# A change to a kernel

A Trainium2 kernel in raw Bass. Each change is traced through the code before it is run; then its result is given, and at the end why.

## The inputs

From the reference program:

~~~python
kernel_name = 'mk_prb_d1_jaxref_r4_a5c8c1'
~~~

The reference program's inputs, by name, type and shape:

~~~text
L0_attn_x: float32 [8, 1024, 256]
L0_attn_Wq: float32 [256, 1024]
L0_attn_bq: float32 [1024]
L0_attn_Wkv: float32 [256, 256]
L0_attn_bkv: float32 [256]
L0_attn_Wo: float32 [1024, 256]
L0_ffn_W_r: float32 [256, 256]
L0_ffn_W_k: float32 [256, 256]
L0_ffn_W_v: float32 [256, 256]
L0_ffn_mu_r: float32 [256]
L0_ffn_mu_k: float32 [256]
~~~

## The kernel

This version passes the check below. Parts that the changes do not touch are left out, as marked.

~~~python
import concourse.bass as bass
from concourse import mybir
from contextlib import ExitStack
B, T, E = 8, 1024, 256
H, D = 8, 128
P = 128
CT = E // P
CHUNK = 256
TPC = CHUNK // P
# ... lines 10 to 45 stand in the diff
    G_BANK[u] = (k + 1) % 3
G_ORDER = [(0, u) for it in range(LEAD, STEPS) for u in FILL[it]]
for lead in range(LEAD):
    G_ORDER += [(0, u) for u in FILL[STEPS + lead]] + [(1, u) for u in FILL[lead]]
G_FIRST = [(None, u) for u in START] + [(0, u) for lead in range(LEAD) for u in FILL[lead]]
def used_before(order, k):
    bank = G_BANK.get(order[k][1], 0)
    for back in range(1, len(order)):
        if G_BANK.get(order[k - back][1], 0) == bank:
            return k - back, order[k - back]
    return None
def t_banks(s):
    n = s // H + 1
# ... lines 59 to 64 stand in the diff
    x_v = x_d.rearrange("b (c t p) e -> (b c) p t e", t=TPC, p=P)
    out_v = out_d.rearrange("b (n p) e -> (b n) p e", p=P)
    with ExitStack() as ctx:
        def sb(name, shape, dt=F):
            return ctx.enter_context(nc.sbuf_tensor(name, shape, dt))
        def pb(name, shape):
            return ctx.enter_context(nc.psum_tensor(name, shape, F))
        def sem(name):
            return ctx.enter_context(nc.semaphore(name))
        wq = [sb(f"wq{i}", [P, CT, H * D], R) for i in range(2)]
        wkv = [sb(f"wkv{i}", [P, CT, 2 * D], R) for i in range(2)]
        wo = [sb(f"wo{i}", [P, H, E], R) for i in range(2)]
        wr = [sb(f"wr{i}", [P, CT, E], R) for i in range(2)]
        wk = [sb(f"wk{i}", [P, CT, E], R) for i in range(2)]
        wv = [sb(f"wv{i}", [P, CT, E], R) for i in range(2)]
        bq = sb("bq", [P, H])
        mu = sb("mu", [P, 4])
        omu = sb("omu", [P, 4])
        bkv = sb("bkv", [P, 2 * D])
# ... lines 84 to 94 stand in the diff
        vare = sb("vare", [P, TPC])
# ... lines 96 to 102 stand in the diff
        ka = sb("ka", [P, CT, CHUNK])
# ... lines 104 to 112 stand in the diff
        pT = [pb(f"pT{i}", [P, 512]) for i in range(2)]
        pO = pb("pO", [P, 512])
        pG = pb("pG", [P, 512])
        x_loaded = [sem(f"x_loaded{c}") for c in range(NC)]
        mu_loaded = sem("mu_loaded")
        k_terms_loaded = sem("k_terms_loaded")
        q_terms_loaded = sem("q_terms_loaded")
        omu_ready = sem("omu_ready")
        NAMES = ("wkv", "wq0", "wq1", "wk", "wr", "wv", "wo0", "wo1")
        w_loaded = {name: sem(f"{name}_loaded") for name in NAMES}
# ... lines 123 to 128 stand in the diff
        var_ready = sem("var_ready")
        rstd_ready = sem("rstd_ready")
        xn_ready = sem("xn_ready")
        xnt_ready = sem("xnt_ready")
        xnt_zero = sem("xnt_zero")
        xt_ready = sem("xt_ready")
        kv_ready = sem("kv_ready")
        kt_hi = sem("kt_hi")
        kt_ready = sem("kt_ready")
        v_hi = sem("v_hi")
        v_ready = sem("v_ready")
        q_sum = sem("q_sum")
        q_hi = sem("q_hi")
        q_ready = sem("q_ready")
# ... lines 143 to 156 left out
        masked = sem("masked")
        exp_done = sem("exp_done")
        rec_ready = sem("rec_ready")
        normed = sem("normed")
        t_filled = sem("t_filled")
        t_hi = sem("t_hi")
        t_lo = sem("t_lo")
        pv_done = sem("pv_done")
        o_hi = sem("o_hi")
        o_lo = sem("o_lo")
        dve_passed = sem("dve_passed")
        pool_passed = sem("pool_passed")
        STAGE = {"wq0": X[:, 0:CT, 0:H * D // 2],
                 "wq1": X[:, 0:CT, H * D // 2:H * D],
                 "wkv": X[:, 2, 0:CT * 2 * D].rearrange("p (t n) -> p t n", t=CT),
                 "wk": X[:, 3, 0:CT * E].rearrange("p (t n) -> p t n", t=CT),
                 "wr": X[:, 2:2 + CT, T - E:T],
                 "wv": gate[:, :, :],
                 "wo0": X[:, 0:H // 2, E:2 * E],
                 "wo1": X[:, 0:H // 2, 2 * E:3 * E]}
        W = {"wq0": [w[:, :, 0:H * D // 2] for w in wq], "wq1": [w[:, :, H * D // 2:H * D] for w in wq],
             "wkv": wkv, "wk": wk, "wr": wr, "wv": wv,
# ... lines 179 to 184 stand in the diff
            k = G_BANK.get(u, 0)
            return pS[k - 1][:, 1, :] if k else pG[:, :]
        block = ctx.enter_context(nc.Block())
        @block.sync
        def _(sp):
            sp.dma_start(xtok[:, 0, :, :], x_v[0, :, :, :]).then_inc(x_loaded[0], 16)
            def load(name, src):
                sp.dma_start(STAGE[name], src.rearrange("(t p) n -> p t n", p=P)).then_inc(w_loaded[name], 16)
            load("wkv", wkv_d)
            load("wq0", wq_d[:, 0:H * D // 2])
            sp.dma_start(kpos[:, :, :], petok_d.rearrange("(n p) d -> p n d", p=P)).then_inc(k_terms_loaded, 16)
            load("wk", wk_d)
            load("wq1", wq_d[:, H * D // 2:H * D])
# ... lines 198 to 204 left out
            for i, name in enumerate(("wo0", "wo1")):
                sp.dma_start(STAGE[name], wo_v[:, i * H // 2:(i + 1) * H // 2, :]).then_inc(w_loaded[name], 16)
            def store(b, c, t):
                sp.wait_ge(out_ready, b * NT + c * TPC + t + 1)
                sp.dma_start(out_v[bass.ds(b * NT + c * TPC + t, 1), :, :].rearrange("a p e -> (a p) e"),
                             xtok[:, c, t, :]).then_inc(stored[c], 16)
            with sp.Fori(0, B) as b:
                for c in range(NC):
                    for t in range(TPC):
                        store(b, c, t)
                    sp.wait_ge(stored[c], (b + 1) * (16 * TPC))
# ... lines 216 to 218 left out
            for c in range(NC):
                sp.wait_ge(stored[c], 16 * TPC * B)
                sp.wait_ge(x_loaded[c], 16 * (B + 1))
        @block.gpsimd
        def _(pool):
            nc.gpsimd.memset(ident[:, :], 0.0).then_inc(consts, 1)
            nc.gpsimd.memset(half[:, :], -0.5).then_inc(consts, 1)
            nc.gpsimd.memset(mask[:, :], 0.0).then_inc(consts, 1)
# ... lines 227 to 235 stand in the diff
            def split_xt(n, slot):
                pool.wait_ge(xnt_ready, n + 1)
                nc.gpsimd.tensor_tensor(xt[1][:, slot, :, :], xnt[:, slot, :, 1:CHUNK + 1],
                                        xt[0][:, slot, :, :].bitcast(F), ALU.subtract).then_inc(xt_ready, 1)
# ... lines 240 to 281 stand in the diff
                        split_xt(chunk_no(b, c), c % 2)
                    elif kind == "KV" and c < NC:
                        split_v(chunk_no(b, c), c)
                    elif kind == "Q":
                        split_q(chunk_no(b, c), c % 2, p, 0)
            inv_std(0)
            split_xt(0, 0)
            pool.wait_ge(k_terms_loaded, 32)
            nc.gpsimd.tensor_tensor(kpos[:, :, :], kpos[:, :, :],
                                    bkv[:, 0:D].rearrange("p (a n) -> p a n", a=1).broadcast_to((P, NT, D)),
# ... lines 292 to 298 stand in the diff
                turn(0, it)
            with pool.Fori(0, B) as b:
                for it in range(LEAD, STEPS):
                    turn(b, it)
                for it in range(LEAD):
                    turn(b, STEPS + it)
                    turn(b + 1, it)
        @block.scalar
        def _(act):
# ... lines 308 to 311 left out
            def weight_hi(name, tiles):
                act.wait_ge(w_loaded[name], 16)
                nc.scalar.copy(W[name][0][:, tiles, :], STAGE[name][:, tiles, :]).then_inc(w_hi[name], 1)
            def xt_out(b, c):
                n = chunk_no(b, c)
                slot = c % 2
                act.wait_ge(filled["XT"], n + 1)
                g = g_bank("XT", c, 0).rearrange("p (t n) -> p t n", t=CT)
                if c % NC:
                    nc.scalar.copy(xnt[:, slot, :, 0:1], xnt[:, 1 - slot, :, CHUNK:CHUNK + 1])
                nc.scalar.copy(xt[0][:, slot, :, :], g)
                nc.scalar.copy(xnt[:, slot, :, 1:CHUNK + 1], g).then_inc(xnt_ready, 1)
            def kt_out(b, c):
                act.wait_ge(filled["KT"], chunk_no(b, c) + 1)
                k0 = (c % NC) * CHUNK
                nc.scalar.activation(kt[0][:, k0:k0 + CHUNK], g_bank("KT", c, 0)[:, 0:CHUNK], ACT.Copy, scale=-1.0
                                     ).then_inc(kt_hi, 1)
# ... lines 329 to 338 stand in the diff
                for t in range(CT):
                    m = (1 - which) * CT + t
                    nc.scalar.activation(mix[:, t, :], xnt[:, slot, t, 0:CHUNK], ACT.Copy,
                                         scale=omu[:, m:m + 1]).then_inc(prev_ready, 1)
            def mix_out(n, which):
# ... lines 344 to 358 stand in the diff
                    for m, (k, nk) in enumerate(t_banks(s)):
                        u = T_FIRST[s] + m
                        act.wait_ge(t_filled, b * T_BODY + u + 1)
# ... lines 362 to 374 stand in the diff
                    elif kind == "KT":
                        if c == NC:
                            act.wait_ge(s_filled, (b + 1) * STEPS)
                        kt_out(b, c)
                    elif kind == "KV" and c < NC:
                        v_out(b, c)
                    elif kind == "FK":
                        act.wait_ge(filled["FK"], b * NC + c + 1)
# ... lines 383 to 386 left out
                    elif kind == "FR":
                        act.wait_ge(filled["FR"], b * NC + c + 1)
                        nc.scalar.activation(gate[:, :, :], g_bank(kind, c, p).rearrange("p (t n) -> p t n", t=TPC),
                                             ACT.Tanh, scale=0.5).then_inc(tanh_ready, 1)
                    elif kind == "Q":
                        q_out(b, c, p)
                c, i = it // PER, it % PER
                if it < STEPS:
                    if i == 0:
                        mix_before(chunk_no(b, c), c % 2, 1)
                    if i == MIX_AT - 1:
                        act.wait_ge(xnt_ready, chunk_no(b, c + 1) + 1)
                        if c == NC - 1:
                            act.wait_ge(xnt_zero, b + 2)
# ... lines 401 to 413 stand in the diff
            xt_out(None, 0)
            act.wait_ge(xnt_ready, 1)
            act.wait_ge(xnt_zero, 1)
            act.wait_ge(omu_ready, 1)
            mix_before(0, 0, 0)
            weight_hi("wq0", slice(0, CT))
            weight_hi("wq1", slice(0, CT))
            kt_out(None, 0)
# ... lines 422 to 428 stand in the diff
                if it in LATE:
                    weight_hi(*LATE[it])
            with act.Fori(0, B) as b:
                for it in range(LEAD, STEPS):
                    turn(b, it)
                for it in range(LEAD):
# ... lines 435 to 437 left out
        def _(dve):
            def norm_stats(n, slot, b):
                dve.wait_ge(x_loaded[slot], 16 if b is None else 16 * ((b + 1) if slot else (b + 2)))
                for t in range(TPC):
                    nc.vector.bn_stats(stats[:, t, :], xtok[:, slot, t, :]).then_inc(bn_done, 1)
                dve.wait_ge(bn_done, n * 2 * TPC + TPC)
                dve.sem_inc(dve_passed, 1)
                for t in range(TPC):
                    nc.vector.bn_aggr(mv[:, t, :], stats[:, t, :]).then_inc(bn_done, 1)
                dve.wait_ge(bn_done, n * 2 * TPC + 2 * TPC)
                nc.vector.tensor_scalar_add(vare[:, :], mv[:, :, 1], EPS).then_inc(var_ready, 1)
            def norm_apply(n, slot):
                dve.wait_ge(rstd_ready, n + 1)
                for t in range(TPC):
                    nc.vector.tensor_scalar(xn[:, t, :], xtok[:, slot, t, :], mv[:, t, 0:1], rstd[:, t:t + 1],
                                            ALU.subtract, ALU.mult).then_inc(xn_ready, 1)
            def kv_out(b, c):
                n = chunk_no(b, c)
# ... lines 456 to 464 stand in the diff
                dve.wait_ge(kt_hi, chunk_no(b, c) + 1)
                k0 = (c % NC) * CHUNK
                nc.vector.scalar_tensor_tensor(kt[1][:, k0:k0 + CHUNK], g_bank("KT", c, 0)[:, 0:CHUNK], -1.0,
                                               kt[0][:, k0:k0 + CHUNK].bitcast(F), ALU.mult, ALU.subtract
                                               ).then_inc(kt_ready, 1)
            def q_out(b, c, p):
                n = chunk_no(b, c)
                dve.wait_ge(filled["Q"], chunk_no(b, c) * PAIRS + p + 1)
                if b is not None or p > 1:
                    dve.wait_ge(q_ready, 2 * (n * PAIRS + p - 1))
                t0 = (c % NC) * CHUNK
                for i in range(2):
                    h = 2 * p + i
                    nc.vector.scalar_tensor_tensor(qtmp[:, p % 2, i, :],
                                                   g_bank("Q", c, p)[:, i * CHUNK:(i + 1) * CHUNK], bq[:, h:h + 1],
                                                   pet[:, t0:t0 + CHUNK], ALU.add, ALU.add).then_inc(q_sum, 1)
            def token_mix(n, slot, which):
                n = 2 * n + which
                x_now = xnt[:, slot, :, 1:CHUNK + 1]
                dve.wait_ge(prev_ready, n * CT + CT)
                for t in range(CT):
                    m = (1 - which) * CT + t
                    nc.vector.scalar_tensor_tensor(mix[:, t, :], x_now[:, t, :], mu[:, m:m + 1], mix[:, t, :],
                                                   ALU.mult, ALU.add).then_inc(mix_ready, 1)
# ... lines 489 to 491 left out
            def weight_lo(name, tiles, done=1):
                dve.wait_ge(w_hi[name], done)
                nc.vector.tensor_tensor(W[name][1][:, tiles, :], STAGE[name][:, tiles, :],
                                        W[name][0][:, tiles, :].bitcast(F), ALU.subtract).then_inc(w_lo[name], 1)
            weight_lo("wkv", slice(0, CT))
            dve.wait_ge(mu_loaded, 16)
            nc.vector.tensor_scalar(omu[:, :], mu[:, :], -1.0, 1.0, ALU.mult, ALU.add).then_inc(omu_ready, 1)
            weight_lo("wq0", slice(0, CT))
            weight_lo("wq1", slice(0, CT))
            dve.wait_ge(kpos_ready, 1)
            kv_out(None, 0)
            token_mix(0, 0, 0)
            kt_out(None, 0)
            dve.wait_ge(q_terms_loaded, 32)
            q_out(None, 0, 0)
# ... lines 507 to 523 stand in the diff
                    for m, (k, nk) in enumerate(t_banks(s)):
                        u = T_FIRST[s] + m
                        dve.wait_ge(t_hi, b * T_BODY + u + 1)
                        nc.vector.tensor_tensor(pt[1][:, (s // 2) % 2, k:k + nk, half_q],
# ... lines 528 to 533 stand in the diff
                        if c == NC:
                            nc.vector.memset(xnt[:, 0, :, 0:1], 0.0).then_inc(xnt_zero, 1)
                    elif kind == "KV":
                        kv_out(b, c)
                    elif kind == "KT":
                        kt_out(b, c)
                    elif kind == "Q":
                        q_out(b, c, p)
                    elif kind == "FV":
                        dve.wait_ge(tanh_ready, n + 1)
                        dve.wait_ge(filled["FV"], n + 1)
                        nc.vector.scalar_tensor_tensor(gate[:, :, :], gate[:, :, :], 1.0,
                                                       g_bank(kind, c, p).rearrange("p (t n) -> p t n", t=TPC),
                                                       ALU.add, ALU.mult).then_inc(gated_ready, 1)
                        dve.wait_ge(gated_ready, n + 1)
                        nc.vector.scalar_tensor_tensor(xtok[:, c, :, :], gate[:, :, :], 0.5, xtok[:, c, :, :],
                                                       ALU.mult, ALU.add).then_inc(mixed, 1)
                    elif kind == "WO":
                        dve.wait_ge(mixed, n + 1)
                        dve.wait_ge(filled["WO"], b * NT + c * TPC + p + 1)
                        nc.vector.tensor_tensor(xtok[:, c, p, :], g_bank(kind, c, p)[:, 0:E], xtok[:, c, p, :], ALU.add
                                                ).then_inc(out_ready, 1)
# ... lines 556 to 568 stand in the diff
                        token_mix(n, (c + 1) % 2, 0)
# ... lines 570 to 599 stand in the diff
                    name, tiles = LATE[it]
                    weight_lo(name, tiles, len([x for i, x in LATE.items() if i <= it and x[0] == name]))
            with dve.Fori(0, B) as b:
                for it in range(LEAD, STEPS):
                    turn(b, it)
                for it in range(LEAD):
# ... lines 606 to 608 left out
        def _(pe):
            PASSES = ((0, 0), (0, 1), (1, 0))
            def product(out, terms, start=True):
                n = len(terms) * len(PASSES)
                k = 0
                for a, m in terms:
                    for i, j in PASSES:
                        last = nc.tensor.matmul(out, a[i], m[j], start=start and k == 0, stop=k == n - 1)
                        k += 1
                return last
            def wait_emptied(b, u):
                kind, c, p = u
                n = chunk_no(b, c)
                if kind == "XT":
                    pe.wait_ge(xnt_ready, n + 1)
                elif kind == "KV":
                    pe.wait_ge(kv_ready, 2 * n + 2)
                elif kind == "KT":
                    pe.wait_ge(kt_ready, n + 1)
                elif kind == "Q":
                    pe.wait_ge(q_sum, (n * PAIRS + p) * 2 + 2)
                elif kind == "FK":
                    pe.wait_ge(relu_ready, n + 1)
                elif kind == "FR":
                    pe.wait_ge(tanh_ready, n + 1)
                elif kind == "FV":
                    pe.wait_ge(gated_ready, n + 1)
                else:
                    pe.wait_ge(out_ready, b * NT + c * TPC + p + 1)
            def fill(b, u, row, place):
                kind, c, p = u
                out = g_bank(kind, c, p)
                if row is None:
# ... lines 642 to 650 left out
                slot = c % 2
                if kind == "XT":
                    pe.wait_ge(xn_ready, n * TPC + TPC)
                    for ct in range(CT):
                        for t in range(TPC):
                            o = ct * CHUNK + t * P
                            last = nc.tensor.transpose(out[:, o:o + P], xn[:, t, ct * P:(ct + 1) * P], ident[:, :])
                elif kind == "KV":
                    pe.wait_ge(xt_ready, n + 1)
                    for t in range(TPC):
                        last = product(out[:, t * 2 * D:(t + 1) * 2 * D],
                                       [([x[:, slot, ct, t * P:(t + 1) * P] for x in xt],
                                         [w[:, ct, :] for w in wkv]) for ct in range(CT)])
# ... lines 664 to 670 stand in the diff
                        last = product(out[:, i * CHUNK:(i + 1) * CHUNK],
                                       [([w[:, ct, h * D:(h + 1) * D] for w in wq],
                                         [x[:, slot, ct, :] for x in xt]) for ct in range(CT)])
                elif kind == "FK":
                    pe.wait_ge(mix_split, (b * NC + c) * 2 + 1)
                    for j in range(CT):
                        last = product(out[:, j * CHUNK:(j + 1) * CHUNK],
                                       [([w[:, ct, j * P:(j + 1) * P] for w in wk],
                                         [m[:, ct, :] for m in mh]) for ct in range(CT)])
                elif kind == "FR":
                    pe.wait_ge(mix_split, (b * NC + c) * 2 + 2)
                    for t in range(TPC):
                        last = product(out[:, t * E:(t + 1) * E],
                                       [([m[:, ct, t * P:(t + 1) * P] for m in mh],
                                         [w[:, ct, :] for w in wr]) for ct in range(CT)])
                elif kind == "FV":
                    pe.wait_ge(ka_split, b * NC + c + 1)
                    for t in range(TPC):
                        last = product(out[:, t * E:(t + 1) * E],
                                       [([m[:, ct, t * P:(t + 1) * P] for m in kh],
                                         [w[:, ct, :] for w in wv]) for ct in range(CT)])
                elif kind == "WO":
                    pe.wait_ge(o_lo, (b * NT + c * TPC + p + 1) * PAIRS)
                    last = product(out[:, 0:E], [([o[:, h, :] for o in ot], [w[:, h, :] for w in wo])
                                                for h in range(H)])
                last.then_inc(filled[kind], 1)
            def turn(b, it, row=None, place=0):
                first_row = isinstance(b, int)
                first = it - PV_LAG
                if 0 <= first < STEPS and first % 2 == 0:
                    pair = first // 2
                    nk = first // H + 1
                    if first % PER == 0:
                        pe.wait_ge(v_ready, b * NC + first // PER + 1)
                    if pair or not first_row:
                        pe.wait_ge(o_lo, b * (STEPS // 2) + pair)
                    pe.wait_ge(t_lo, b * T_BODY + T_FIRST[first + 2])
                    last = product(pO[:, 0:2 * P],
                                   [([x[:, k, :] for x in v], [x[:, pair % 2, k, :] for x in pt])
                                    for k in range(nk)])
# ... lines 711 to 738 stand in the diff
                        wait_emptied(b, [u for it in range(SHARED) for u in FILL[it]
                                         if G_BANK[u] == s - SHARED + 1][-1])
                    halves = 1 if qi < 4 else 2
# ... lines 742 to 751 stand in the diff
                if u[0] == "Q" and u[2] % 2 == 0:
                    pe.wait_ge(w_lo[f"wq{u[2] // 2}"], 1)
                fill(None, u, None, 0)
            pe.wait_ge(w_lo["wk"], 1)
            for it in range(LEAD):
                if ("FR", 0, 0) in FILL[it]:
# ... lines 758 to 762 left out
            with pe.Fori(0, B) as b:
                for it in range(LEAD, STEPS):
                    turn(b, it, b, 0)
                for it in range(LEAD):
                    turn(b, STEPS + it, b, 0)
                    turn(b + 1, it, b, 1)
def _positions():
    import numpy as np
    pos = np.arange(T, dtype=np.float32)[:, None]
    inv = np.exp(np.float32(-np.log(10000.0)) * np.arange(0, D, 2, dtype=np.float32) / np.float32(D))
    ang = (pos * inv.astype(np.float32)[None, :]).astype(np.float32)
    pe = np.zeros((T, D), np.float32)
# ... lines 775 to 777 left out
def kernel(L0_attn_x, L0_attn_Wq, L0_attn_bq, L0_attn_Wkv, L0_attn_bkv, L0_attn_Wo, L0_ffn_W_r, L0_ffn_W_k,
           L0_ffn_W_v, L0_ffn_mu_r, L0_ffn_mu_k):
    import numpy as np
    import concourse.bacc as bacc
    from concourse.bass_utils import run_bass_kernel_spmd
    pe = _positions()
    arrays = {
# ... lines 785 to 788 left out
        "wr": np.asarray(L0_ffn_W_r).T,
        "wk": np.asarray(L0_ffn_W_k).T,
        "wv": np.asarray(L0_ffn_W_v).T,
        "bq": np.asarray(L0_attn_bq).reshape(H, D).T,
        "bkv": np.tile(np.asarray(L0_attn_bkv)[None, :], (P, 1)),
        "mu": np.concatenate([np.asarray(L0_ffn_mu_r).reshape(CT, P), np.asarray(L0_ffn_mu_k).reshape(CT, P)]).T,
        "pet": pe.T,
# ... lines 796 to 802 stand in the diff
    build(nc, *args, out)
    r = run_bass_kernel_spmd(nc, [{name + "_dram": a for name, a in arrays.items()}], core_ids=[0])
    return r.results[0]["out_dram"]
~~~

## The check

Each version is built for the chip and then run in the instruction-level simulator with its race detector on. The run must end, and the outputs must be finite and agree with the reference within bounds. A version can fail by a data race, a semaphore race, a deadlock, NaN or inf, wrong values, a read of memory that it has not written, or a refusal by the build. The simulator fills memory that was never written with NaN and refuses most reads of bytes that still belong to an earlier tile.

## Change 1, to the kernel above

~~~diff
--- before.py
+++ after.py
@@ -10,36 +10,39 @@
 NC = T // CHUNK
 NT = T // P
 PAIRS = H // 2
+SUB = P // H
 STEPS = NT * H
 SCALE = float(D) ** -0.5
 EPS = 1e-5
 MASKED = 1e30
 HUGE = 3e38
-T_LAG = 3
-PV_LAG = 6
-XBUF = 4
+T_LAG = 5
+PV_LAG = 8
+XBUF = 5
+NARROW = 4
 MIX_AT = 12
-LEAD = 7
+LEAD = 9
 LAST_IT = STEPS + LEAD
 PER = TPC * H
 def fillers():
     at = {it: [] for it in range(LAST_IT)}
     for c in range(NC):
-        turns = {2: ("FK", c, 0), 4: ("Q", c, 3), 7: ("XT", c + 1, 0), 8: ("FV", c, 0),
-                 9: ("KV", c + 1, 0), 10: ("Q", c + 1, 0), 11: ("KT", c + 1, 0), 12: ("Q", c + 1, 1),
-                 13: ("WO", c, 0), 14: ("Q", c + 1, 2)}
+        turns = {1: ("FK", c, 0), 4: ("FR", c, 0), 5: ("XT", c + 1, 0), 6: ("FV", c, 0),
+                 7: ("KV", c + 1, 0), 8: ("Q", c + 1, 0), 9: ("KT", c + 1, 0), 10: ("Q", c + 1, 1),
+                 11: ("Q", c + 1, 2), 13: ("Q", c + 1, 3), 15: ("WO", c, 0)}
         if c == NC - 1:
-            turns = {2: ("FK", c, 0), 4: ("Q", c, 3), 7: ("XT", c + 1, 0), 8: ("FV", c, 0),
-                     9: ("KV", c + 1, 0), 11: ("Q", c + 1, 0), 12: ("Q", c + 1, 1), 13: ("WO", c, 0),
-                     14: ("Q", c + 1, 2), 15: ("KT", c + 1, 0)}
+            turns = {i: u for i, u in turns.items() if u[0] not in ("KT", "WO")} | {14: ("WO", c, 0), 15: ("KT", c + 1, 0)}
         for i, u in sorted(turns.items()):
             at[c * PER + i].append(u)
-        at[c * PER + PER + 5].append(("WO", c, 1))
     for c in range(NC):
-        at[c * PER + 6].append(("FR", c, 0))
+        at[c * PER + PER + 7].append(("WO", c, 1))
     return at
 FILL = fillers()
-START = [("XT", 0, 0), ("KV", 0, 0), ("KT", 0, 0)] + [("Q", 0, p) for p in range(PAIRS - 1)]
+START = [("XT", 0, 0), ("KV", 0, 0), ("KT", 0, 0)] + [("Q", 0, p) for p in range(PAIRS)]
+def slot_of(s):
+    return XBUF + s if s < NARROW else (s - NARROW) % XBUF
+def width(s):
+    return s // H * P + (s % H + 1) * SUB
 SHARED = NT // 2 * H
 G_BANK = {u: k % 3 for k, u in enumerate(START)}
 for k, u in enumerate([u for it in range(SHARED) for u in FILL[it]]):
@@ -59,6 +62,8 @@
     return [(k, min(4, n - k)) for k in range(0, n, 4)]
 T_FIRST = [sum(len(t_banks(r)) for r in range(s)) for s in range(STEPS + 1)]
 T_BODY = T_FIRST[STEPS]
+N_FIRST = [sum(1 if r % H == H - 1 else 2 for r in range(s)) for s in range(STEPS + 1)]
+N_BODY = N_FIRST[STEPS]
 def build(nc, x_d, wq_d, wkv_d, wo_d, wr_d, wk_d, wv_d, bq_d, bkv_d, mu_d, pet_d, petok_d, out_d):
     F, R = mybir.dt.float32, mybir.dt.float32r
     ALU, ACT = mybir.AluOpType, mybir.ActivationFunctionType
@@ -84,11 +89,13 @@
         kpos = sb("kpos", [P, NT, D])
         pet = sb("pet", [P, T])
         mask = sb("mask", [P, T])
+        steps_of = sb("steps_of", [P, H, SUB])
         ident = sb("ident", [P, P])
         kt = [sb(f"kt{i}", [P, T], R) for i in range(2)]
         v = [sb(f"v{i}", [P, NT, D], R) for i in range(2)]
         xtok = sb("xtok", [P, NC, TPC, E])
         xn = sb("xn", [P, TPC, E])
+        kv = sb("kv", [P, TPC, 2 * D])
         stats = sb("stats", [P, TPC, 6])
         mv = sb("mv", [P, TPC, 2])
         rstd = sb("rstd", [P, TPC])
@@ -96,7 +103,7 @@
         half = sb("half", [P, TPC])
         xnt = sb("xnt", [P, 2, CT, CHUNK + 1])
         xt = [sb(f"xt{i}", [P, 2, CT, CHUNK], R) for i in range(2)]
-        qt = [sb(f"qt{i}", [P, 2, H, CHUNK], R) for i in range(2)]
+        qt = [sb(f"qt{i}", [P, 2, CHUNK // SUB, H, SUB], R) for i in range(2)]
         qtmp = sb("qtmp", [P, 2, 2, CHUNK])
         mix = sb("mix", [P, CT, CHUNK])
         mh = [sb(f"mh{i}", [P, CT, CHUNK], R) for i in range(2)]
@@ -104,9 +111,10 @@
         kh = [sb(f"kh{i}", [P, CT, CHUNK], R) for i in range(2)]
         gate = sb("gate", [P, TPC, E])
         X = sb("X", [P, XBUF, T])
-        bias = sb("bias", [P, XBUF])
-        total = sb("total", [P, XBUF])
-        rec = sb("rec", [P, XBUF])
+        Xn = sb("Xn", [P, NARROW, P])
+        bias = sb("bias", [P, XBUF + NARROW])
+        total = sb("total", [P, XBUF + NARROW])
+        rec = sb("rec", [P, XBUF + NARROW])
         pt = [sb(f"pt{i}", [P, 2, NT, 2 * P], R) for i in range(2)]
         ot = [sb(f"ot{i}", [P, H, P], R) for i in range(2)]
         pS = [pb(f"pS{i}", [P, 2, 512]) for i in range(2)]
@@ -123,6 +131,8 @@
         w_hi = {name: sem(f"{name}_hi") for name in NAMES}
         w_lo = {name: sem(f"{name}_lo") for name in NAMES}
         consts = sem("consts")
+        tri_made = sem("tri_made")
+        tri_ready = sem("tri_ready")
         kpos_ready = sem("kpos_ready")
         filled = {k: sem(f"filled_{k}") for k in ("XT", "KV", "KT", "Q", "FK", "FR", "FV", "WO")}
         bn_done = sem("bn_done")
@@ -179,6 +189,9 @@
              "wo0": [w[:, 0:H // 2, :] for w in wo], "wo1": [w[:, H // 2:H, :] for w in wo]}
         LATE = {1: ("wr", slice(0, CT)), 2: ("wv", slice(0, CT)),
                 3: ("wo0", slice(0, 2)), 4: ("wo0", slice(2, 4)), 5: ("wo1", slice(0, 2)), 6: ("wo1", slice(2, 4))}
+        def x_row(s, lo, hi):
+            j = slot_of(s)
+            return X[:, j, lo:hi] if j < XBUF else Xn[:, j - XBUF, lo:hi]
         def chunk_no(b, c):
             return 0 if b is None else b * NC + c
         def g_bank(*u):
@@ -227,9 +240,19 @@
             pool.wait_ge(consts, 3)
             nc.gpsimd.affine_select(out=ident[:, :], in_=ident[:, :], compare_op=ALU.not_equal, fill=1.0,
                                     base=0, pattern=[[-1, P]], channel_multiplier=1).then_inc(consts, 1)
-            tri = mask[:, T - P:T]
-            nc.gpsimd.affine_select(out=tri, in_=tri, compare_op=ALU.is_ge, fill=MASKED,
-                                    base=0, pattern=[[-1, P]], channel_multiplier=1).then_inc(consts, 1)
+            nc.gpsimd.memset(steps_of[:, :, :], MASKED).then_inc(tri_made, 1)
+            pool.wait_ge(tri_made, 1)
+            nc.gpsimd.affine_select(out=steps_of[:, :, :], in_=steps_of[:, :, :], compare_op=ALU.is_ge, fill=0.0,
+                                    base=0, pattern=[[-SUB, H], [0, SUB]], channel_multiplier=1
+                                    ).then_inc(tri_made, 1)
+            pool.wait_ge(tri_made, 2)
+            nc.gpsimd.affine_select(out=steps_of[:, :, :], in_=steps_of[:, :, :], compare_op=ALU.is_ge, fill=0.0,
+                                    base=SUB - 1, pattern=[[SUB, H], [0, SUB]], channel_multiplier=-1
+                                    ).then_inc(tri_made, 1)
+            pool.wait_ge(tri_made, 3)
+            nc.gpsimd.affine_select(out=steps_of[:, :, :], in_=steps_of[:, :, :], compare_op=ALU.is_gt, fill=0.0,
+                                    base=0, pattern=[[SUB, H], [1, SUB]], channel_multiplier=-1
+                                    ).then_inc(tri_made, 1)
             def inv_std(n):
                 pool.wait_ge(var_ready, n + 1)
                 nc.gpsimd.tensor_tensor(rstd[:, :], vare[:, :], half[:, :], ALU.pow).then_inc(rstd_ready, 1)
@@ -240,42 +263,45 @@
             def split_v(n, c):
                 pool.wait_ge(v_hi, n + 1)
                 tiles = slice(c * TPC, (c + 1) * TPC)
-                nc.gpsimd.tensor_tensor(v[1][:, tiles, :], xn[:, :, D:2 * D], v[0][:, tiles, :].bitcast(F),
+                nc.gpsimd.tensor_tensor(v[1][:, tiles, :], kv[:, :, D:2 * D], v[0][:, tiles, :].bitcast(F),
                                         ALU.subtract).then_inc(v_ready, 1)
             def split_q(n, slot, p, i):
                 pool.wait_ge(q_hi, n * PAIRS + p + 1)
                 h = 2 * p + i
-                nc.gpsimd.tensor_tensor(qt[1][:, slot, h, :], qtmp[:, p % 2, i, :], qt[0][:, slot, h, :].bitcast(F),
-                                        ALU.subtract).then_inc(q_ready, 1)
+                nc.gpsimd.tensor_tensor(qt[1][:, slot, :, h, :],
+                                        qtmp[:, p % 2, i, :].rearrange("p (t q) -> p t q", q=SUB),
+                                        qt[0][:, slot, :, h, :].bitcast(F), ALU.subtract).then_inc(q_ready, 1)
             def split_mix(n, which):
                 pool.wait_ge(mix_hi, 2 * n + which + 1)
                 nc.gpsimd.tensor_tensor(mh[1][:, :, :], mix[:, :, :], mh[0][:, :, :].bitcast(F),
                                         ALU.subtract).then_inc(mix_split, 1)
             def turn(b, it):
-                s = it - 1
+                s = it - 2
                 if 0 <= s < STEPS:
-                    w = (s // H + 1) * P
-                    j = s % XBUF
+                    w = width(s)
+                    j = slot_of(s)
                     pool.wait_ge(rec_ready, b * STEPS + s + 1)
                     pool.sem_inc(pool_passed, 1)
-                    nc.gpsimd.tensor_scalar(X[:, j, 0:w], X[:, j, 0:w], rec[:, j:j + 1], 1.0,
+                    if s % H < H - 1:
+                        nc.gpsimd.memset(x_row(s, w, (s // H + 1) * P), 0.0).then_inc(normed, 1)
+                    nc.gpsimd.tensor_scalar(x_row(s, 0, w), x_row(s, 0, w), rec[:, j:j + 1], 1.0,
                                             ALU.mult, ALU.mult).then_inc(normed, 1)
                 for kind, c, p in FILL[it - 1] if it else []:
                     if kind == "Q":
                         split_q(chunk_no(b, c), c % 2, p, 1)
                 c, i = it // PER, it % PER
                 if it < STEPS:
-                    if i == 2:
+                    if i == 1:
                         inv_std(chunk_no(b, c + 1))
                     if i == 2:
                         split_mix(chunk_no(b, c), 1)
-                    if i == 4:
+                    if i == 3:
                         pool.wait_ge(ka_hi, b * NC + c + 1)
                         nc.gpsimd.tensor_tensor(kh[1][:, :, :], ka[:, :, :], kh[0][:, :, :].bitcast(F),
                                                 ALU.subtract).then_inc(ka_split, 1)
                     if i == MIX_AT + 1:
                         split_mix(chunk_no(b, c + 1), 0)
-                elif it == STEPS + 4:
+                elif it == STEPS + 6:
                     split_v(chunk_no(b, NC), 0)
                 for kind, c, p in FILL[it]:
                     if kind == "XT":
@@ -292,7 +318,7 @@
                                     ALU.add).then_inc(kpos_ready, 1)
             split_v(0, 0)
             split_mix(0, 0)
-            for p in range(PAIRS - 1):
+            for p in range(PAIRS):
                 split_q(0, 0, p, 0)
                 split_q(0, 0, p, 1)
             for it in range(LEAD):
@@ -329,10 +355,11 @@
             def v_out(b, c):
                 act.wait_ge(kv_ready, 2 * chunk_no(b, c) + 2)
                 tiles = slice((c % NC) * TPC, (c % NC + 1) * TPC)
-                nc.scalar.copy(v[0][:, tiles, :], xn[:, :, D:2 * D]).then_inc(v_hi, 1)
+                nc.scalar.copy(v[0][:, tiles, :], kv[:, :, D:2 * D]).then_inc(v_hi, 1)
             def q_out(b, c, p):
                 act.wait_ge(q_sum, (chunk_no(b, c) * PAIRS + p) * 2 + 2)
-                nc.scalar.copy(qt[0][:, c % 2, 2 * p:2 * p + 2, :], qtmp[:, p % 2, :, :]).then_inc(q_hi, 1)
+                nc.scalar.copy(qt[0][:, c % 2, :, 2 * p:2 * p + 2, :].rearrange("p t i q -> p i t q"),
+                               qtmp[:, p % 2, :, :].rearrange("p i (t q) -> p i t q", q=SUB)).then_inc(q_hi, 1)
             def mix_before(n, slot, which):
                 if which or not isinstance(n, int):
                     act.wait_ge(mix_split, 2 * n + which)
@@ -344,15 +371,22 @@
                 act.wait_ge(mix_ready, (2 * n + which + 1) * CT)
                 nc.scalar.copy(mh[0][:, :, :], mix[:, :, :]).then_inc(mix_hi, 1)
             def turn(b, it):
+                s = it - 1
+                if 0 <= s < STEPS:
+                    w = width(s)
+                    j = slot_of(s)
+                    act.wait_ge(masked, b * STEPS + s + 1)
+                    nc.scalar.activation(x_row(s, 0, w), x_row(s, 0, w), ACT.Exp, bias=bias[:, j:j + 1],
+                                         scale=-1.0, accum_out=total[:, j:j + 1]).then_inc(exp_done, 1)
                 first = it - PV_LAG
                 if 0 <= first < STEPS and first % 2 == 0:
                     pair = first // 2
                     act.wait_ge(pv_done, b * (STEPS // 2) + pair + 1)
-                    h = first % H
-                    if h == 0 and not (isinstance(b, int) and pair == 0):
+                    q0 = first % H * SUB
+                    if q0 == 0 and not (isinstance(b, int) and pair == 0):
                         act.wait_ge(filled["WO"], b * NT + first // H)
-                    nc.scalar.copy(ot[0][:, h:h + 2, :],
-                                   pO[:, 0:2 * P].rearrange("p (h q) -> p h q", h=2)).then_inc(o_hi, 1)
+                    nc.scalar.copy(ot[0][:, :, q0:q0 + 2 * SUB].rearrange("p h (t q) -> p t h q", t=2),
+                                   pO[:, 0:2 * P].rearrange("p (t h q) -> p t h q", t=2, h=H)).then_inc(o_hi, 1)
                 s = it - T_LAG
                 if 0 <= s < STEPS:
                     half_q = slice((s % 2) * P, (s % 2 + 1) * P)
@@ -362,13 +396,6 @@
                         nc.scalar.copy(pt[0][:, (s // 2) % 2, k:k + nk, half_q],
                                        pT[u % 2][:, 0:nk * P].rearrange("p (k q) -> p k q", k=nk)
                                        ).then_inc(t_hi, 1)
-                s = it - 1
-                if 0 <= s < STEPS:
-                    w = (s // H + 1) * P
-                    j = s % XBUF
-                    act.wait_ge(masked, b * STEPS + s + 1)
-                    nc.scalar.activation(X[:, j, 0:w], X[:, j, 0:w], ACT.Exp, bias=bias[:, j:j + 1],
-                                         scale=-1.0, accum_out=total[:, j:j + 1]).then_inc(exp_done, 1)
                 for kind, c, p in FILL[it]:
                     if kind == "XT":
                         xt_out(b, c)
@@ -401,13 +428,13 @@
                         mix_before(chunk_no(b, c + 1), (c + 1) % 2, 0)
                     if i == 2:
                         mix_out(chunk_no(b, c), 1)
-                    if i == 4:
+                    if i == 3:
                         act.wait_ge(square_ready, b * NC + c + 1)
                         nc.scalar.copy(kh[0][:, :, :], ka[:, :, :]).then_inc(ka_hi, 1)
                     if i == MIX_AT + 1:
                         act.wait_ge(filled["FR"], b * NC + c + 1)
                         mix_out(chunk_no(b, c + 1), 0)
-                elif it == STEPS + 4:
+                elif it == STEPS + 6:
                     act.wait_ge(pv_done, (b + 1) * (STEPS // 2))
                     v_out(b, NC)
             weight_hi("wkv", slice(0, CT))
@@ -422,7 +449,7 @@
             v_out(None, 0)
             mix_out(0, 0)
             weight_hi("wk", slice(0, CT))
-            for p in range(PAIRS - 1):
+            for p in range(PAIRS):
                 q_out(None, 0, p)
             for it in range(LEAD):
                 turn(0, it)
@@ -456,9 +483,12 @@
                 dve.wait_ge(filled["KV"], chunk_no(b, c) + 1)
                 g = g_bank("KV", c, 0).rearrange("p (t n) -> p t n", t=TPC)
                 tiles = slice((c % NC) * TPC, (c % NC + 1) * TPC)
-                nc.vector.tensor_tensor(xn[:, :, 0:D], g[:, :, 0:D], kpos[:, tiles, :], ALU.add
+                if not (b is None):
+                    dve.wait_ge(v_ready, n)
+                    dve.wait_ge(filled["KT"], n)
+                nc.vector.tensor_tensor(kv[:, :, 0:D], g[:, :, 0:D], kpos[:, tiles, :], ALU.add
                                         ).then_inc(kv_ready, 1)
-                nc.vector.tensor_tensor(xn[:, :, D:2 * D], g[:, :, D:2 * D],
+                nc.vector.tensor_tensor(kv[:, :, D:2 * D], g[:, :, D:2 * D],
                                         bkv[:, D:2 * D].rearrange("p (a n) -> p a n", a=1).broadcast_to((P, TPC, D)),
                                         ALU.add).then_inc(kv_ready, 1)
             def kt_out(b, c):
@@ -507,17 +537,22 @@
             weight_lo("wk", slice(0, CT))
             q_out(None, 0, 1)
             q_out(None, 0, 2)
-            dve.wait_ge(consts, 5)
+            q_out(None, 0, 3)
+            dve.wait_ge(tri_made, 4)
+            dve.wait_ge(consts, 4)
+            nc.vector.tensor_reduce(mask[:, T - SUB:T], steps_of[:, :, :].rearrange("p h c -> p c h"),
+                                    mybir.AxisListType.X, ALU.max).then_inc(tri_ready, 1)
+            dve.wait_ge(tri_ready, 1)
             def turn(b, it):
                 first_row = isinstance(b, int)
                 first = it - PV_LAG
                 if 0 <= first < STEPS and first % 2 == 0:
                     pair = first // 2
                     dve.wait_ge(o_hi, b * (STEPS // 2) + pair + 1)
-                    h = first % H
-                    nc.vector.tensor_tensor(ot[1][:, h:h + 2, :],
-                                            pO[:, 0:2 * P].rearrange("p (h q) -> p h q", h=2),
-                                            ot[0][:, h:h + 2, :].bitcast(F), ALU.subtract).then_inc(o_lo, 1)
+                    q0 = first % H * SUB
+                    o_out = [o[:, :, q0:q0 + 2 * SUB].rearrange("p h (t q) -> p t h q", t=2) for o in ot]
+                    nc.vector.tensor_tensor(o_out[1], pO[:, 0:2 * P].rearrange("p (t h q) -> p t h q", t=2, h=H),
+                                            o_out[0].bitcast(F), ALU.subtract).then_inc(o_lo, 1)
                 s = it - T_LAG
                 if 0 <= s < STEPS:
                     half_q = slice((s % 2) * P, (s % 2 + 1) * P)
@@ -528,6 +563,11 @@
                                                 pT[u % 2][:, 0:nk * P].rearrange("p (k q) -> p k q", k=nk),
                                                 pt[0][:, (s // 2) % 2, k:k + nk, half_q].bitcast(F),
                                                 ALU.subtract).then_inc(t_lo, 1)
+                s = it - 1
+                if 0 <= s < STEPS:
+                    j = slot_of(s)
+                    dve.wait_ge(exp_done, b * STEPS + s + 1)
+                    nc.vector.reciprocal(rec[:, j:j + 1], total[:, j:j + 1]).then_inc(rec_ready, 1)
                 for kind, c, p in FILL[it]:
                     n = chunk_no(b, c)
                     if kind == "XT":
@@ -556,13 +596,12 @@
                 c, i = it // PER, it % PER
                 if it < STEPS:
                     n = chunk_no(b, c)
-                    if i == 2:
+                    if i == 0:
                         norm_stats(chunk_no(b, c + 1), (c + 1) % NC, b)
                     elif i == 1:
                         token_mix(n, c % 2, 1)
-                    elif i == 5:
-                        dve.wait_ge(v_ready, n + 1)
-                        dve.wait_ge(filled["KT"], n + 1)
+                    elif i == 3:
+                        dve.wait_ge(filled["XT"], n + 1)
                         norm_apply(chunk_no(b, c + 1), (c + 1) % NC)
                     elif i == MIX_AT:
                         n = chunk_no(b, c + 1)
@@ -570,30 +609,21 @@
                 s = it
                 if s < STEPS:
                     qi = s // H
-                    w = (qi + 1) * P
-                    j = s % XBUF
+                    w = width(s)
+                    j = slot_of(s)
                     if qi < 4:
                         scores = pS[s % 2][:, 0, 0:w]
                         m = mask[:, T - w:T]
-                        o = X[:, j, 0:w]
+                        o = x_row(s, 0, w)
                     else:
                         scores = pS[s % 2][:, :, 0:w // 2]
                         m = mask[:, T - w:T].rearrange("p (a n) -> p a n", a=2)
-                        o = X[:, j, 0:w].rearrange("p (a n) -> p a n", a=2)
-                    if s >= XBUF:
-                        dve.wait_ge(t_filled, b * T_BODY + T_FIRST[s - XBUF + 1])
-                    elif not first_row:
-                        dve.wait_ge(t_filled, (b - 1) * T_BODY + T_FIRST[STEPS + s - XBUF + 1])
+                        o = x_row(s, 0, w).rearrange("p (a n) -> p a n", a=2)
                     dve.wait_ge(s_filled, b * STEPS + s + 1)
                     dve.sem_inc(dve_passed, 1)
                     nc.vector.tensor_tensor_reduce(out=o, in0=scores, in1=m, scale=SCALE, scalar=HUGE,
                                                    op0=ALU.add, op1=ALU.min,
                                                    accum_out=bias[:, j:j + 1]).then_inc(masked, 1)
-                s = it - 1
-                if 0 <= s < STEPS:
-                    j = s % XBUF
-                    dve.wait_ge(exp_done, b * STEPS + s + 1)
-                    nc.vector.reciprocal(rec[:, j:j + 1], total[:, j:j + 1]).then_inc(rec_ready, 1)
             for it in range(LEAD):
                 turn(0, it)
                 if it in LATE:
@@ -664,7 +694,7 @@
                 elif kind == "KT":
                     pe.wait_ge(kv_ready, 2 * n + 2)
                     for t in range(TPC):
-                        last = nc.tensor.transpose(out[:, t * P:(t + 1) * P], xn[:, t, 0:D], ident[:, :])
+                        last = nc.tensor.transpose(out[:, t * P:(t + 1) * P], kv[:, t, 0:D], ident[:, :])
                 elif kind == "Q":
                     for i in range(2):
                         h = 2 * p + i
@@ -711,28 +741,27 @@
                     last.then_inc(pv_done, 1)
                 s = it - T_LAG
                 if 0 <= s < STEPS:
-                    pe.wait_ge(normed, b * STEPS + s + 1)
+                    pe.wait_ge(normed, b * N_BODY + N_FIRST[s + 1])
                     for m, (k, nk) in enumerate(t_banks(s)):
                         u = T_FIRST[s] + m
                         if u >= 2 or not first_row:
                             pe.wait_ge(t_lo, b * T_BODY + u - 1)
                         for i in range(nk):
                             last = nc.tensor.transpose(pT[u % 2][:, i * P:(i + 1) * P],
-                                                       X[:, s % XBUF, (k + i) * P:(k + i + 1) * P],
+                                                       x_row(s, (k + i) * P, (k + i + 1) * P),
                                                        ident[:, :])
                         last.then_inc(t_filled, 1)
                 for u in FILL[it]:
                     fill(b, u, row, place)
                 s = it
                 if s < STEPS:
-                    qi, h = s // H, s % H
-                    c, t = qi // TPC, qi % TPC
-                    w = (qi + 1) * P
+                    qi = s // H
+                    c = qi // TPC
+                    w = width(s)
                     n = chunk_no(b, c)
                     if s % PER == 0:
                         pe.wait_ge(kt_ready, n + 1)
-                    if t == 0:
-                        pe.wait_ge(q_ready, n * H + h + 1)
+                        pe.wait_ge(q_ready, n * H + H)
                     if s >= 2 or not first_row:
                         pe.wait_ge(masked, b * STEPS + s - 1)
                     if SHARED <= s < SHARED + 2:
@@ -742,10 +771,11 @@
                     wn = w // halves
                     for a in range(halves):
                         last = product(pS[s % 2][:, a, 0:wn],
-                                       [([q[:, c % 2, h, t * P:(t + 1) * P] for q in qt],
+                                       [([q[:, c % 2, s % PER, :, :].rearrange("p h q -> p (h q)")
+                                         for q in qt],
                                          [k[:, a * wn:(a + 1) * wn] for k in kt])])
                     last.then_inc(s_filled, 1)
-            pe.wait_ge(consts, 5)
+            pe.wait_ge(consts, 4)
             fill(None, START[0], None, 0)
             pe.wait_ge(w_lo["wkv"], 1)
             for u in START[1:]:
@@ -796,7 +826,7 @@
         "petok": pe,
     }
     arrays = {name: np.ascontiguousarray(a) for name, a in arrays.items()}
-    nc = bacc.Bacc("TRN2", target_bir_lowering=False, num_devices=1)
+    nc = bacc.Bacc("TRN2", target_bir_lowering=False, num_devices=1, dynamic_dma_scratch_size=1024)
     args = [nc.dram_tensor(name + "_dram", a.shape, mybir.dt.from_np(a.dtype), kind="ExternalInput").ap()
             for name, a in arrays.items()]
     out = nc.dram_tensor("out_dram", (B, T, E), mybir.dt.float32, kind="ExternalOutput").ap()
~~~

### Trace

1. The hunks, in order.
- Constants: T_LAG 3→5, PV_LAG 6→8, XBUF 4→5, LEAD 7→9. New: SUB=16, NARROW=4, `slot_of`, `width`. The filler table moves and START gains Q3.
- N_FIRST and N_BODY are added.
- SBUF: `steps_of`, `kv`, `Xn` are new, `qt` is reshaped, and bias/total/rec have 9 columns. Semaphores `tri_made` and `tri_ready`, and helper `x_row`, are new.
- Pool: mask construction, `kv` in split_v, strided split_q, padding memset, normalisation at it-2, and moved inv_std, ka split and split_v.
- ACT: exp moves first; qt and ot layouts change; the kh copy moves to i==3 and late v_out to STEPS+6.
- DVE: kv_out gains waits, the mask is reduced, reciprocal moves earlier, norm_stats/apply move to 0/3, and the t_filled waits go.
- PE: KT reads kv; `normed` and `q_ready` counts, score operands and `consts` 4 change.
- Host: DMA scratch becomes 1024.

2. Meaning of a step. A step is now 16 queries × 8 heads. `qt[:, slot, s%PER, :, :]` is [P,8,16], contiguous, so 128 stationary columns. CHUNK/SUB = 16 = PER, so the index is in range. Widths: s=0 gives 16; s=31 gives 3·128+128=512 in one bank; s=32 gives 528, two halves of 264; s=63 gives 1024, two of 512. No output exceeds a bank.

3. Mask. Three selects keep MASKED where p-16h>=0, 15+16h-p>=0 and 16h+c-p>0, so for the owning h, c > p%16. The maximum over h lands in `mask[:, T-SUB:T]`. Each Pool select waits on its predecessor. DVE waits `tri_made` 4 and `consts` 4: three memsets plus the ident select make exactly 4. The reduce output is [P,16], and `tri_ready` is waited. Values agree with the causal diagonal.

4. Are columns past w stale when transposed? s=0 writes 0:16, and PE transposes 0:128. Pool's `memset(x_row(s, w, (s // H + 1) * P), 0.0)` fills 16:128. Increments: two per step, one where s%8==7, so N_FIRST[1]=2, N_FIRST[8]=15, N_BODY=120. PE waits `b * N_BODY + N_FIRST[s + 1]`, matching. Probabilities beyond w are therefore zero in PV.

5. Removed waits: two `t_filled` waits before DVE writes X. For s=9, slot (9-4)%5=0, last used by s=4. PE turn 9 transposes s=4, then issues scores 9. The Trainium skill's TensorE page says MATMULs start and complete in program order, so `s_filled` 10 implies the read is over, and DVE waits it. Cross-row: 59..63 hold slots 0..4 and are transposed at STEPS+0..4; next-row s=4..8 take the same slots at lead 4..8, later each time. s=0..3 use Xn, a whole row apart. The same chain covers the padding memset, via rec_ready, and rec, via `normed`.

6. Weight staging in X and gate. s=4 writes slot 0 columns 0:80, while wo0/wo1 stage from column 256; columns past 256 are reached at s=16, after LATE ends at 6. Gate: tanh (FR) now runs at turn 4, and wv is staged there. ACT reads it after turn 2; DVE's weight_lo follows DVE turn 2. ACT turn 4 waits `masked` 4, produced in DVE turn 3, later in the FIFO. Ordered.

7. FV(0) at turn 6 is now inside the lead; does PE read wv[1] too early? The lines after the FR test are left out. But PE turn 5 scores wait `masked` 4, again after DVE's weight_lo("wv"). Closed without the unseen lines. FR's own wr wait sits under the printed `if ("FR", 0, 0) in FILL[it]:`, body unseen.

8. `kv` lifetime. kv_out for n waits `v_ready` n and `filled["KT"]` n. Tightest case: chunk 4(b+1) is written at 55, KT is read at 63, and V is copied and split at STEPS+6=70. The next kv_out is lead 7, with n=4(b+1)+1, and both waits name the completed chunk. The last PV (first=62) is also at 70, and ACT waits all pv_done before v_out. PE's first next-row PV is lead 8, after v_ready.

9. xn, rstd. norm_stats is at DVE 0, inv_std at Pool 1, norm_apply at DVE 3 after `filled["XT"]` n+1, PE XT at 5. No cycle; xn has no V reader left.

10. pt and ot. ACT writes pair p+2 at turn 2p+9; PV of p is turn 2p+8 and its pv_done is waited earlier on ACT. Row crossing: pair 30 at STEPS+4, next s=0 at lead 5. WO(c,0) needs four PVs, the last at 16c+14, and runs at 15 (62 for c=3, where DVE turn 62 delivers o_lo before its fillers). WO(3,1) is at lead 7, the next ot write at lead 8, waiting filled WO 8(b+1).

11. Q. Q0..Q3 are at 8,10,11,13, and Pool's last half is at 14. PE turn 16 waits `n*H+H`=8 per chunk. At 11, q_out waits for p=0's two splits, done at Pool 9. Start: q_out p=3 waits 4, supplied by p=0 and 1; Q3 uses wq1, already awaited at p=2.

12. Banks. Seven START units end in bank 0; FK takes bank 1 = pS[0][:,1,:]. FK moved to lead 1: is s=62's score read over? Turn (b+1,0) waits masked 64(b+1)-1, which is s=62. FR in bank 2 at lead 4 follows the wait for s=63 at turn 1. At turn 55 KV then WO share bank 0; kv_ready frees it without needing WO. WO(3,1) now follows next-row XT in bank 0; used_before gives row and unit, though the lines using them are left out.

13. mix/mh. FK at 1 is consumed by ACT in turn 1, before mix_out at 2. FR waits mix_split 2n+2 from Pool 2. The relu and square lines are left out.

14. KT(4) at 63: ACT waits s_filled 64(b+1), PE scores 63 wait only masked through s=61, already made. No cycle.

15. Space: weights 49152; small and constants 14400; kt/v 16384; xtok/xn/kv 12288; stats 88; xnt/xt/qt/qtmp 49168; mix to gate 14336; X/Xn/columns 22636; pt/ot 40960. Total 219412, below 229376-1024=228352. Every printed DMA in use is issued by sync, so SWDGE rings are not exercised. PSUM remains 4+2+1+1=8 banks.

16. Operand shapes: ot output is (t,h,q), three free dimensions, which fits the three 3-D patterns named for tensor_tensor. PSUM is touched only by PE, ACT and DVE; Pool touches only SBUF.

17. No fault follows. The riskiest access is DVE's unguarded overwrite of an X slot, closed by `dve.wait_ge(s_filled, b * STEPS + s + 1)` behind PE's transposes. Residual doubt lies in the bank waits left out and builder acceptance of the small scratch. The forecast is a pass.

Verdict before the run: it passes the check (chance of passing: 82 in 100).

### Result

The version passed the check. It also gave the right result on a Trainium2 chip.

## Why change 1 passed

A near version failed with a data race:

~~~text
RaceCondition: Single-core race (core 0)
WRITE(X) without proper synchronization with prior op READ(X) which is PE instruction #1550, but this WRITE is only synchronized with PE instructions through #1549.
Prior Instruction I-6236 :  PE Matmult wait:S[t_lo]>=R[PE_tmp_6233] out=[dt.float32@pT0_set:[[512, 128], [1, 128]]] in=[dt.float32@ident_set:[[128, 128], [1, 128]], dt.float32@X_set:[[6144, 128], [1, 128]]] start_tensor_calc=True stop_tensor_calc=True is_transpose=True tile_size=(128, 128) tile_position=(0, 0) 
[cut]
~~~

From that version to this one (the hunks that bear on the fault; 3 others are left out):

~~~diff
--- before.py
+++ after.py
@@ -19,7 +19,8 @@
 T_LAG = 5
 PV_LAG = 8
-XBUF = 6
+XBUF = 5
+NARROW = 4
 MIX_AT = 12
-LEAD = 8
+LEAD = 9
 LAST_IT = STEPS + LEAD
 PER = TPC * H
@@ -39,4 +40,6 @@
 FILL = fillers()
 START = [("XT", 0, 0), ("KV", 0, 0), ("KT", 0, 0)] + [("Q", 0, p) for p in range(PAIRS)]
+def slot_of(s):
+    return XBUF + s if s < NARROW else (s - NARROW) % XBUF
 def width(s):
     return s // H * P + (s % H + 1) * SUB
@@ -109,7 +112,8 @@
         gate = sb("gate", [P, TPC, E])
         X = sb("X", [P, XBUF, T])
-        bias = sb("bias", [P, XBUF])
-        total = sb("total", [P, XBUF])
-        rec = sb("rec", [P, XBUF])
+        Xn = sb("Xn", [P, NARROW, P])
+        bias = sb("bias", [P, XBUF + NARROW])
+        total = sb("total", [P, XBUF + NARROW])
+        rec = sb("rec", [P, XBUF + NARROW])
         pt = [sb(f"pt{i}", [P, 2, NT, 2 * P], R) for i in range(2)]
         ot = [sb(f"ot{i}", [P, H, P], R) for i in range(2)]
@@ -186,4 +190,7 @@
         LATE = {1: ("wr", slice(0, CT)), 2: ("wv", slice(0, CT)),
                 3: ("wo0", slice(0, 2)), 4: ("wo0", slice(2, 4)), 5: ("wo1", slice(0, 2)), 6: ("wo1", slice(2, 4))}
+        def x_row(s, lo, hi):
+            j = slot_of(s)
+            return X[:, j, lo:hi] if j < XBUF else Xn[:, j - XBUF, lo:hi]
         def chunk_no(b, c):
             return 0 if b is None else b * NC + c
@@ -604,17 +611,13 @@
                     qi = s // H
                     w = width(s)
-                    j = s % XBUF
+                    j = slot_of(s)
                     if qi < 4:
                         scores = pS[s % 2][:, 0, 0:w]
                         m = mask[:, T - w:T]
-                        o = X[:, j, 0:w]
+                        o = x_row(s, 0, w)
                     else:
                         scores = pS[s % 2][:, :, 0:w // 2]
                         m = mask[:, T - w:T].rearrange("p (a n) -> p a n", a=2)
-                        o = X[:, j, 0:w].rearrange("p (a n) -> p a n", a=2)
-                    if s >= XBUF:
-                        dve.wait_ge(t_filled, b * T_BODY + T_FIRST[s - XBUF + 1])
-                    elif not first_row:
-                        dve.wait_ge(t_filled, (b - 1) * T_BODY + T_FIRST[STEPS + s - XBUF + 1])
+                        o = x_row(s, 0, w).rearrange("p (a n) -> p a n", a=2)
                     dve.wait_ge(s_filled, b * STEPS + s + 1)
                     dve.sem_inc(dve_passed, 1)
@@ -746,5 +749,5 @@
                         for i in range(nk):
                             last = nc.tensor.transpose(pT[u % 2][:, i * P:(i + 1) * P],
-                                                       X[:, s % XBUF, (k + i) * P:(k + i + 1) * P],
+                                                       x_row(s, (k + i) * P, (k + i + 1) * P),
                                                        ident[:, :])
                         last.then_inc(t_filled, 1)
~~~

The easiest place to break is reuse of an X slot across batch rows, because DVE now writes X with no `t_filled` wait.

The near version used `s % XBUF` with six slots. The message shows this as the X stride 6144 = 6·1024. Since 64 % 6 = 4, step 0 of the next row reuses slot 0, last held by s=60. The wait `T_FIRST[STEPS + s - XBUF + 1]` is then T_FIRST[59], which covers only s through 58. `s_filled` for step 0 covers PE through those scores. PE's next turn has first = 65-8 = 57, which is odd, so it starts with the transposes of s=60. That matches a write synchronised through #1549 against a read at #1550 that waits `t_lo`. The exact pair is likely, since the message prints no slot.

Here `slot_of` puts s=0..3 in `Xn` and leaves 60 steps for five slots, 60 % 5 = 0. So s=59..63 hold slots 0..4, are transposed at lead 0..4, and are replaced at lead 4..8. In PE turn s the transposes of s-5 precede the scores of s, so `dve.wait_ge(s_filled, b * STEPS + s + 1)` covers the read. The rule comes from the code plus the Trainium skill's TensorE page: MATMULs start and complete in program order.

The trace in hindsight. Step 5 decided it: s=9 against s=4 within a row, and 59..63 against 4..8 across rows, both closed by PE order and `s_filled`. It tested the very boundary that failed in the near version. The 219412-byte sum, N_BODY=120 and the pair and lead turns recount correctly. Steps 7, 12 and 13 touched left-out lines (the FR wait on wr, the uses of `used_before`, the relu and square code). Step 15's limit with a 1024-byte scratch was an assumption. The pass settles that the build accepts the kernel and that the simulator finds no race in those places. The separate chip run gave the right result. The near version on a chip: not run.

To carry over. When a lag, ring size or slot map changes in a loop carried across rows, list which step last held each slot at the row boundary. Check that the wait, or the in-order PE work before the awaited increment, covers that step's read, especially when the ring does not divide the steps per row.
